# A change to a kernel

A Trainium2 kernel in raw Bass. Each change is traced through the code before it is run; then its result is given, and at the end why.

## The inputs

From the reference program:

~~~python
kernel_name = 'mk_decoder_preln_d2_seqx_r8_04e0b0'
~~~

The reference program's inputs, by name, type and shape:

~~~text
x: float32 [1, 1024, 128]
ctx_768: float32 [1, 6404, 96]
mask_BxS2_bf1: bool [1, 6404]
L0_attn_qkv_w: float32 [384, 128]
L0_attn_q_norm_w: float32 [128]
L0_attn_k_norm_w: float32 [128]
L0_attn_lr_proj_w: float32 [12, 128]
L0_attn_lr_proj_b: float32 [12]
L0_attn_w0: float32 [4, 64, 32]
L0_attn_w1: float32 [4, 32, 64]
L0_attn_w2: float32 [4, 64, 32]
L0_xattn_Wq: float32 [128, 128]
L0_xattn_bq: float32 [128]
L0_xattn_Wk: float32 [96, 128]
L0_xattn_bk: float32 [128]
L0_xattn_Wv: float32 [96, 128]
L0_xattn_bv: float32 [128]
L0_xattn_Wo: float32 [128, 128]
L0_xattn_bo: float32 [128]
L0_ffn_router_w: float32 [160, 128]
L0_ffn_expert_bias: float32 [160]
L0_ffn_w_gate: float32 [160, 64, 128]
L0_ffn_w_down: float32 [160, 128, 64]
L0_ffn_w_gate_shared: float32 [64, 128]
L0_ffn_w_down_shared: float32 [128, 64]
L1_attn_in_proj_w: float32 [128, 512]
L1_attn_conv_w: float32 [256, 4]
L1_attn_conv_b: float32 [256]
L1_attn_x_proj_w: float32 [256, 40]
L1_attn_dt_proj_w: float32 [8, 256]
L1_attn_dt_proj_b: float32 [256]
L1_attn_A_log: float32 [256, 16]
L1_attn_D: float32 [256]
L1_attn_out_proj_w: float32 [256, 128]
L1_attn_ln_g: float32 [128]
L1_attn_ln_b: float32 [128]
L1_xattn_g_norm: float32 [128]
L1_xattn_Wq: float32 [128, 512]
L1_xattn_Wkv: float32 [96, 1024]
L1_xattn_null_kv: float32 [2, 64]
L1_xattn_q_scale: float32 [64]
L1_xattn_k_scale: float32 [64]
L1_xattn_Wo: float32 [512, 128]
L1_xattn_g_out: float32 [128]
L1_ffn_router_gate: float32 [8, 128]
L1_ffn_w_gate: float32 [8, 512, 128]
L1_ffn_router_up: float32 [8, 128]
L1_ffn_w_up: float32 [8, 512, 128]
L1_ffn_router_down: float32 [8, 512]
L1_ffn_w_down: float32 [8, 128, 512]
~~~

## The kernel

This version passes the check below. Parts that the changes do not touch are left out, as marked.

~~~python
import numpy as np
import concourse.bass as bass
from concourse import mybir
from contextlib import ExitStack
P = 128
TOKENS = 1024
TILES = TOKENS // P
D = 128
F32 = mybir.dt.float32
BF16 = mybir.dt.bfloat16
FP16 = mybir.dt.float16
U8 = mybir.dt.uint8
# ... lines 13 to 18 left out
        self.engine, self.semaphore, self.count, self.turn = engine, semaphore, 0, 0
# ... lines 20 to 28 left out
def norm_statistics(nc, step, x, stats, moments, eps, variance):
    for t in range(TILES):
        ins = nc.vector.bn_stats(stats[:, t, :], x[:, t, :])
    step(ins)
    for t in range(TILES):
        ins = nc.vector.bn_aggr(moments[:, t, :], stats[:, t, :])
    step(ins)
    return nc.vector.tensor_scalar(variance, moments[:, :, 1], eps, None, ALU.add)
def norm_apply(nc, x, moments, rstd, out):
    for t in range(TILES):
        ins = nc.vector.tensor_scalar(out[:, t, :], x[:, t, :], moments[:, t, 0:1], rstd[:, t:t + 1],
                                      ALU.subtract, ALU.mult)
    return ins
# ... lines 42 to 77 left out
def opening_stage(nc, k, d):
    with ExitStack() as ctx:
        sb = lambda name, shape, dt=F32: ctx.enter_context(nc.sbuf_tensor("a_" + name, shape, dt))
        ps = lambda name, shape: ctx.enter_context(nc.psum_tensor("a_" + name, shape, F32))
        sem = lambda name: k.semaphore("a_" + name)
        x, ident = k.x, k.ident
# ... lines 84 to 108 left out
        stats, moments = sb("stats", [P, TILES, 6]), sb("moments", [P, TILES, 2])
        var, rstd = sb("var", [P, TILES]), sb("rstd", [P, TILES])
        xn, xnT = sb("xn", [P, TILES, D]), sb("xnT", [P, TOKENS])
# ... lines 112 to 127 left out
        A, bA, M = sb("A", [P, 3, P]), sb("bA", [P, 3, P]), sb("M", [P, 3, P])
        aI = sb("aI", [P, ROUNDS, P])
        wsq, wn, wr, wnew, ninit = [sb(n, [P, 3, DHID]) for n in ("wsq", "wn", "wr", "wnew", "ninit")]
        half, mhalf = sb("half", [P, 3]), sb("mhalf", [P, 16])
        psK, psV, psT = ps("K", [P, 2, 512]), ps("V", [P, 512]), ps("T", [P, 4, P])
        B = [ps(f"b{i}", [P, 512]) for i in range(4)]
        load_c, consts, patched = sem("load_c"), sem("consts"), sem("patched")
        got_ctx = [sem(f"got_ctx{s}") for s in range(2)]
        k1_mm, v1_mm, first_mm, k1_tr = [sem(n) for n in ("k1_mm", "v1_mm", "first_mm", "k1_tr")]
        squared, v1_done, v0_done, k0_done, hi_done = [
            sem(n) for n in ("squared", "v1_done", "v0_done", "k0_done", "hi_done")]
        masked, null_sum, null_root, null_done = [sem(n) for n in ("masked", "null_sum", "null_root", "null_done")]
        summed, rooted, scaled, kn_done, nulled, lo_done, k0_split, split = [
            sem(n) for n in ("summed", "rooted", "scaled", "kn_done", "nulled", "lo_done", "k0_split", "split")]
        st_k0, st_v0, st_v1, st_k1 = [[sem(f"{n}{s}") for s in range(2)] for n in ("st_k0_", "st_v0_", "st_v1_", "st_k1_")]
        x_loaded, load, dve = sem("x_loaded"), sem("load"), sem("dve")
        to_pow, from_pow = sem("to_pow"), sem("from_pow")
        to_sqrt, from_sqrt = sem("to_sqrt"), sem("from_sqrt")
        s_xn, s_xT, s_tr = sem("xn"), sem("xT"), sem("tr")
# ... lines 147 to 154 left out
        s_A, s_Asb, s_A2, s_M, s_XTp, s_Xp = sem("A"), sem("Asb"), sem("A2"), sem("M"), sem("XTp"), sem("Xp")
        s_wsq, s_wtot, s_wnew, s_wT, s_fast = sem("wsq"), sem("wtot"), sem("wnew"), sem("wT"), sem("fast")
        LOADS_C, LOADS = 9, 7
# ... lines 158 to 769 left out
HALF = TOKENS // 2
TILES_IN_TURN = 4
def banks_in_turn(n):
    bank = [i % 3 if i < n - 1 or i % 3 else 1 for i in range(n)]
# ... lines 774 to 777 left out
def xattn0_stage(nc, k, d):
    with ExitStack() as ctx:
        sb = lambda name, shape, dt=F32: ctx.enter_context(nc.sbuf_tensor("x_" + name, shape, dt))
        ps = lambda name, shape: ctx.enter_context(nc.psum_tensor("x_" + name, shape, F32))
        sem = lambda name: k.semaphore("x_" + name)
        x, ident = k.x, k.ident
# ... lines 784 to 790 left out
        stats, moments = sb("stats", [P, TILES, 6]), sb("moments", [P, TILES, 2])
        var, rstd, mhalf = sb("var", [P, TILES]), sb("rstd", [P, TILES]), k.mhalf
        xn, xnT = sb("xn", [P, TILES, D]), sb("xnT", [P, TOKENS])
# ... lines 794 to 799 left out
        copied = sb("copied", [P, 2, 2, CHUNK0], BF16)
# ... lines 801 to 812 left out
        load, consts, dve = sem("load"), sem("consts"), sem("dve")
        to_pow, from_pow = sem("to_pow"), sem("from_pow")
        s_xn, s_tr, s_xT, s_q, s_qf = sem("xn"), sem("tr"), sem("xT"), sem("q"), sem("qf")
# ... lines 816 to 818 left out
        scored, exped, pv = sem("scored"), sem("exped"), sem("pv")
        max_mm, max_done = sem("max_mm"), sem("max_done")
        m_ready, m_tr, m_row, m_placed = sem("m_ready"), sem("m_tr"), sem("m_row"), sem("m_placed")
        o_copied, s_mm, s_copied, inverted, on_done, y_mm, y_done = [
            sem(n) for n in ("o_copied", "s_mm", "s_copied", "inverted", "on_done", "y_mm", "y_done")]
        LOADS = 5
# ... lines 825 to 853 left out
        with nc.Block() as block:
            @block.sync
            def _(sp):
# ... lines 857 to 859 left out
                def load_keys(heads, cols, loaded):
                    for r, part in K_ROWS:
                        src = d.k0_dram[:, part, cols].rearrange("(h f) n -> f h n", f=16)
# ... lines 863 to 873 left out
                for u in range(UNITS):
                    hg, qh = u // 2, u % 2
                    src = lambda part: d.q0_dram[64 * hg:64 * hg + 64, part, HALF * qh:HALF * qh + HALF]\
# ... lines 877 to 918 left out
            def _(e):
# ... lines 920 to 923 left out
                nc.scalar.activation(qf[:], psE[:, 2:4, :].rearrange("p a b -> p (a b)"), ACT.Identity, bias=bq4[:],
                                     scale=0.25)
                nc.scalar.activation(q_parts[:, 0, :], psE[:, 2:4, :].rearrange("p a b -> p (a b)"), ACT.Identity,
                                     bias=bq4[:], scale=0.25).then_inc(s_qf, 1)
# ... lines 928 to 972 left out
            def _(e):
# ... lines 974 to 1008 left out
                def weigh(u, t):
# ... lines 1010 to 1016 left out
                    for j in range(4):
                        ins = T.matmul(psO[32 * j:32 * j + 32, :], values[:, i, 32 * j:32 * j + 32],
                                       probs[:, n % 2, j, :], start=(t == 0), stop=(t == TILES0 - 1),
                                       skip_group_check=True)
# ... lines 1021 to 1028 left out
                def project(u, entry):
                    e.wait_ge(on_done, u + 1)
                    bank = free_banks(entry)[0]
# ... lines 1032 to 1082 left out
            def _(e):
# ... lines 1084 to 1145 left out
                def add_output(u, entry):
                    e.wait_ge(y_mm, u + 1)
                    xs = x[:, 4 * (u % 2):4 * (u % 2) + 4, :].rearrange("p t f -> p (t f)")
# ... lines 1149 to 1151 left out
                def invert(u, part):
# ... lines 1153 to 1155 left out
                    cols = slice(P * part, P * part + P)
# ... lines 1157 to 1190 left out
def moe0_stage(nc, k, d):
    with ExitStack() as ctx:
        sb = lambda name, shape, dt=F32: ctx.enter_context(nc.sbuf_tensor("f_" + name, shape, dt))
        sem = lambda name: k.semaphore("f_" + name)
        B = [ctx.enter_context(nc.psum_tensor(f"f_b{i}", [P, 512], F32)) for i in range(8)]
        x, ident = k.x, k.ident
        router, bias = sb("router", [P, EXPERTS]), sb("bias", [P, EXPERTS])
        shared_g, shared_d = sb("shared_g", [P, INTER0]), sb("shared_d", [INTER0, P])
        stats, moments = sb("stats", [P, TILES, 6]), sb("moments", [P, TILES, 2])
        var, rstd, mhalf = sb("var", [P, TILES]), sb("rstd", [P, TILES]), k.mhalf
        xn, xnT = sb("xn", [P, TILES, D]), sb("xnT", [P, TOKENS])
# ... lines 1202 to 1207 left out
        zero = sb("zero", [1, 512])
# ... lines 1209 to 1214 left out
        load, dve, consts = sem("load"), sem("dve"), sem("consts")
        to_pow, from_pow, s_xn, s_tr, s_xT = sem("to_pow"), sem("from_pow"), sem("xn"), sem("tr"), sem("xT")
        s_logits, s_biased, s_probs = sem("logits"), sem("biased"), sem("probs")
        s_comb, c_tr, c_copied, r_copied, c_stored = [sem(n) for n in ("comb", "c_tr", "c_copied", "r_copied", "c_stored")]
# ... lines 1219 to 1221 left out
        silu_done, hidden_done = sem("silu_done"), sem("hidden_done")
        sh_mm, sh_silu = sem("sh_mm"), sem("sh_silu")
        out_mm, out_copied, out_tr, added = sem("out_mm"), sem("out_copied"), sem("out_tr"), sem("added")
        LOADS = 4
# ... lines 1226 to 1232 left out
        with nc.Block() as block:
            @block.sync
            def _(sp):
# ... lines 1236 to 1240 left out
                for h in range(2):
                    cols = slice(512 * h, 512 * h + 512)
                    sp.wait_ge(c_copied, h + 1)
                    sp.dma_start(d.comb_dram[0:P, cols], combT[:, 0, cols]).then_inc(c_stored, 16)
                    sp.wait_ge(r_copied, h + 1)
                    sp.dma_start(d.comb_dram[P:EXPERTS, cols], combT[0:EXPERTS - P, 1, cols]).then_inc(c_stored, 16)
# ... lines 1247 to 1263 left out
            def _(e):
                nc.gpsimd.memset(zero[:], 0.0).then_inc(consts, 1)
                e.wait_ge(to_pow, 1)
                nc.gpsimd.tensor_tensor(rstd[:], var[:], mhalf[:], ALU.pow).then_inc(from_pow, 1)
            @block.scalar
            def _(e):
                e.sem_inc(silu_done, SILU0)
                for j in range(2):
                    e.wait_ge(s_tr, j + 1)
                    nc.scalar.activation(xnT[:, 512 * j:512 * j + 512], B[j][:], ACT.Copy).then_inc(s_xT, 1)
                e.wait_ge(s_biased, 1)
                nc.scalar.activation(probs[:], logits[:], ACT.Sigmoid).then_inc(s_probs, 1)
                for h in range(2):
                    e.wait_ge(sh_mm, h + 1)
                    nc.scalar.activation(shared_h[:, h, :], B[6 + h][0:INTER0, :], ACT.Silu).then_inc(sh_silu, 1)
                for h in range(2):
                    e.wait_ge(c_tr, 2 * h + 1)
                    nc.scalar.activation(combT[:, 0, 512 * h:512 * h + 512], B[6 + h][:], ACT.Copy).then_inc(c_copied, 1)
                def body(c, n, last):
                    for i in range(ITEMS):
                        e.wait_ge(gate_mm, n + (i + 1))
                        e.wait_ge(hidden_done, n + (i + 1 - ITEM_SLOTS + HID0))
                        nc.scalar.activation(act_out[:, i % ITEM_SLOTS, :], gate_ps[i % ITEM_SLOTS][:], ACT.Silu)\
                            .then_inc(silu_done, 1)
                turns(e, body)
                for h in range(2):
                    e.wait_ge(out_mm, 1)
# ... lines 1291 to 1293 left out
            def _(e):
                T = nc.tensor
                e.wait_ge(s_xn, 1)
                for j in range(2):
                    for t in range(4):
                        ins = T.transpose(B[j][:, P * t:P * t + P], xn[:, 4 * j + t, :], ident[:])
                    ins.then_inc(s_tr, 1)
                e.wait_ge(load, 16 * LOADS)
                e.wait_ge(s_xT, 2)
                for t in range(TILES):
                    T.matmul(B[t][:, 0:EXPERTS], xnT[:, P * t:P * t + P], router[:], start=True, stop=True)\
                        .then_inc(s_logits, 1)
                e.wait_ge(s_biased, 1)
                for h in range(2):
                    T.matmul(B[6 + h][0:INTER0, :], shared_g[:], xnT[:, 512 * h:512 * h + 512], start=True, stop=True)\
                        .then_inc(sh_mm, 1)
                def gate(pair, i, n, loaded):
                    if i % 2 == 0:
                        e.wait_ge(w_loaded[pair], loaded)
                    e.wait_ge(silu_done, n + (i + 1 - ITEM_SLOTS + SILU0))
                    T.matmul(gate_ps[i % ITEM_SLOTS][:], weights[:, pair, 0:P],
                             xnT[:, 512 * (i % 2):512 * (i % 2) + 512], start=True, stop=True).then_inc(gate_mm, 1)
                def down(pair, i, n):
                    e.wait_ge(hidden_done, n + (i + 1 + HID0))
                    T.matmul(out_ps[i % 2][:], weights[:, pair, P:2 * P], hidden[:, i % ITEM_SLOTS, :],
                             start=False, stop=False, skip_group_check=True).then_inc(down_mm, 1)
                gate(0, 0, 0, 16)
                gate(0, 1, 0, 16)
                for h in range(2):
                    e.wait_ge(sh_silu, h + 1)
                    T.matmul(out_ps[h][:], shared_d[:], shared_h[:, h, :], start=True, stop=False,
                             skip_group_check=True)
                for h in range(2):
                    e.wait_ge(s_comb, h + 1)
                    for bank, lo, hi in ((B[6 + h], 0, P), (B[2 + h], P, EXPERTS)):
                        for t in range(4):
                            ins = T.transpose(bank[0:hi - lo, P * t:P * t + P], comb[:, 4 * h + t, lo:hi], ident[:])
                        ins.then_inc(c_tr, 1)
                e.wait_ge(r_copied, 2)
                def body(c, n, last):
                    for i in range(ITEMS):
                        if not last or i + 2 < ITEMS:
# ... lines 1336 to 1338 left out
                e.wait_ge(consts, 1)
                for h in range(2):
                    ins = T.matmul(out_ps[h][:], zero[0:1, 0:P], zero[0:1, :], start=False, stop=True,
                                   skip_group_check=True)
                ins.then_inc(out_mm, 1)
                e.wait_ge(out_copied, 2)
                for t in range(TILES):
                    ins = T.transpose(B[6 + t // 4][:, P * (t % 4):P * (t % 4) + P], outT[:, P * t:P * t + P], ident[:])
                ins.then_inc(out_tr, 1)
            @block.vector
            def _(e):
                V = nc.vector
                step = Steps(e, dve)
                e.sem_inc(hidden_done, HID0)
                e.sem_inc(down_mm, DOWN0)
                norm_statistics(nc, step, x, stats, moments, 1e-5, var[:]).then_inc(to_pow, 1)
                e.wait_ge(from_pow, 1)
                norm_apply(nc, x, moments, rstd, xn).then_inc(s_xn, 1)
                e.wait_ge(load, 16 * LOADS)
                for t in range(TILES):
                    e.wait_ge(s_logits, t + 1)
                    ins = V.tensor_tensor(logits[:, t, :], B[t][:, 0:EXPERTS], bias[:], ALU.add)
# ... lines 1361 to 1372 left out
                for h in range(2):
                    rows = slice(4 * h, 4 * h + 4)
                    step(V.scalar_tensor_tensor(comb[:, rows, :], rest[:, rows, :], 0.0, probs[:, rows, :],
                                                ALU.is_lt, ALU.mult))
                    V.tensor_tensor(comb[:, rows, :], comb[:, rows, :],
                                    tscale[:, rows].unsqueeze(2).to_broadcast([P, 4, EXPERTS]), ALU.mult)\
                        .then_inc(s_comb, 1)
                for h in range(2):
                    e.wait_ge(c_tr, 2 * h + 2)
                    V.tensor_copy(combT[0:EXPERTS - P, 1, 512 * h:512 * h + 512], B[2 + h][0:EXPERTS - P, :])\
                        .then_inc(r_copied, 1)
                def body(c, n, last):
                    for i in range(ITEMS):
                        if i % 2 == 0:
                            e.wait_ge(c_loaded[i // 2], c * 32 + 32)
                        e.wait_ge(silu_done, n + (i + 1 + SILU0))
                        e.wait_ge(down_mm, n + (i + 1 - ITEM_SLOTS + DOWN0))
                        V.tensor_tensor(hidden[:, i % ITEM_SLOTS, :], act_out[:, i % ITEM_SLOTS, :],
                                        spread[:, i // 2, 512 * (i % 2):512 * (i % 2) + 512], ALU.mult)\
                            .then_inc(hidden_done, 1)
                turns(e, body)
                e.wait_ge(out_tr, 1)
                for j in range(2):
                    xs = x[:, 4 * j:4 * j + 4, :].rearrange("p t f -> p (t f)")
                    V.tensor_tensor(xs, xs, B[6 + j][:], ALU.add).then_inc(added, 1)
                e.wait_ge(added, 2)
DIN, STATES, DT_RANK, TAPS = 256, 16, 8, 4
CH = DIN // P
PROJ = DT_RANK + 2 * STATES
def mamba_stage(nc, k, d):
    with ExitStack() as ctx:
        sb = lambda name, shape, dt=F32: ctx.enter_context(nc.sbuf_tensor("ssm_" + name, shape, dt))
        sem = lambda name: k.semaphore("ssm_" + name)
# ... lines 1406 to 1424 stand in the diff
        delta, du = sb("delta", [P, CH, TOKENS]), sb("du", [P, CH, TOKENS])
        a = sb("a", [P, CH, STATES])
        a_neg = sb("a_neg", [P, CH * STATES])
# ... lines 1428 to 1462 stand in the diff
                        for j in range(CH):
                            e.wait_ge(S["scanned"], 4 * m + (2 * s + j + 1 + SCAN0))
                            e.wait_ge(S["y_mm"], 4 * m + (2 * s + j - 3 + Y0))
                            nc.gpsimd.tensor_tensor(read[:, s, j, :], state[:, s, j, :], c_rows[:, s, :], ALU.mult)\
                                .then_inc(S["was_read"], 1)
            @block.scalar
            def _(e):
# ... lines 1470 to 1499 stand in the diff
                        for j in range(CH):
                            e.wait_ge(S["scanned"], 4 * m + (2 * s + j + SCAN0))
                            A(B[1][:], delta[:, j, :], ACT.Exp,
                              scale=a_neg[:, bass.ds(2 * m + (s + STATES * j), 1)]).then_inc(S["decayed"], 1)
                        e.wait_ge(S["c_mm"], 2 * m + (s + 1))
                        e.wait_ge(S["was_read"], 4 * m + (2 * s - 2 + READ0))
                        A(c_rows[:, s, :], B[0][:], ACT.Copy).then_inc(S["c_copied"], 1)
# ... lines 1507 to 1584 stand in the diff
                step = Steps(e, S["dve"])
# ... lines 1586 to 1607 stand in the diff
                                                  ALU.mult, ALU.add)
# ... lines 1609 to 1636 stand in the diff
                        for j in range(CH):
                            e.wait_ge(S["scanned"], 4 * m + (2 * s + j - 1 + SCAN0))
                            V.tensor_tensor(drive[:, j, :], du[:, j, :], B[0][:], ALU.mult).then_inc(S["driven"], 1)
                            e.wait_ge(S["driven"], 4 * m + (2 * s + j + 1 + DRIVEN0))
                            e.wait_ge(S["decayed"], 4 * m + (2 * s + j + 1))
# ... lines 1642 to 1657 stand in the diff
MASKED = -1e4
M_PARTS = 2
MAX_BANKS1 = banks_in_turn(8)
def stable_norm(nc, step, x, out, top, stats, moments, var, rstd, to_pow, wait_pow):
    V = nc.vector
    step(V.tensor_reduce(top[:, 0, :], x[:], AX.X, ALU.max))
    step(V.reciprocal(top[:, 1, :], top[:, 0, :]))
    step(V.tensor_tensor(out[:], x[:], top[:, 1, :].unsqueeze(2).to_broadcast([P, TILES, D]), ALU.mult))
    norm_statistics(nc, step, out, stats, moments, 1e-5, var[:]).then_inc(to_pow, 1)
    wait_pow()
    step(norm_apply(nc, out, moments, rstd, out))
CHUNK0, CHUNKS0 = 496, 13
TILES0 = 51
LOADS_IN_UNIT = 26
QS_ROWS = ((0, 0), (16, 1), (32, 0), (48, 0), (64, 2), (96, 1))
QM_PARTS = (0, 1, 0)
LOWEST = -3e38
def xattn1_stage(nc, k, d):
    with ExitStack() as ctx:
        sb = lambda name, shape, dt=F32: ctx.enter_context(nc.sbuf_tensor("y_" + name, shape, dt))
        ps = lambda name, shape: ctx.enter_context(nc.psum_tensor("y_" + name, shape, F32))
        sem = lambda name: k.semaphore("y_" + name)
        x, ident = k.x, k.ident
        ROWS2 = DH1 + M_PARTS
        ks1 = sb("ks1", [P, 2, 2 * KVP], FP16)
        ks2 = sb("ks2", [ROWS2, 2, 2 * KVP], FP16)
        ks1_by_head, ks2_by_head = [t[:].rearrange("p s (j n) -> p s j n", j=2) for t in (ks1, ks2)]
# ... lines 1685 to 1688 left out
        qsq = ks1[:, 1, 8 * TOKENS:8 * TOKENS + 4 * INNER1].bitcast(F32).rearrange("p (s f) -> p s f", s=2)
        q_parts = ks1[:, 1, 0:8 * TOKENS].rearrange("p (a g n) -> p a g n", a=2, g=4)
        wq, wo = sb("wq", [P, INNER1]), sb("wo", [P, 4, D])
        qscale, kscale, g_norm = sb("qscale", [P, 1]), sb("kscale", [P, 1]), sb("g_norm", [P, 1])
        g_out = sb("g_out", [P, D])
        mask_u8, mask_bias = sb("mask_u8", [P, KVT], U8), sb("mask_bias", [P, KVT])
        stats, moments = sb("stats", [P, TILES, 6]), sb("moments", [P, TILES, 2])
        var, rstd, mhalf = sb("var", [P, TILES]), sb("rstd", [P, TILES]), k.mhalf
        top, scale = sb("top", [P, TILES]), sb("scale", [P, TILES])
        xn, xnT = sb("xn", [P, TILES, D]), sb("xnT", [P, TOKENS])
# ... lines 1699 to 1701 left out
        zero, ones = sb("zero", [P, 512], BF16), sb("ones", [P, DH1])
        maxima = sb("maxima", [P, 2, 2, 4, KEY_TURNS])
        running = sb("running", [P, 2, 2, 2, 512], BF16)
        copied = sb("copied", [P, 2, 2 * 512], BF16)
# ... lines 1706 to 1708 left out
        o_sb, recip = xnT[:, 0:512], xnT[:, 512:1024]
        ysum = sb("ysum", [P, TILES, D])
# ... lines 1711 to 1714 left out
        names = ("load consts dve to_pow from_pow xn tr xT wq_done q_mm squared summed rooted q_done q_tr hi_done "
                 "lo_done q_first q_rest ones_in scored exped pv max_mm max_done spare_mm spare_copied merged "
                 "summed_v m_ready m_tr m_row m_placed "
                 "o_mm o_copied s_mm inverted on_done y_mm y_done").split()
        S = {n: sem(n) for n in names}
        k_loaded = [sem(f"k_loaded{s}") for s in range(2)]
        v_loaded = [sem(f"v_loaded{s}") for s in range(2)]
        LOADS = 9
# ... lines 1723 to 1728 left out
        def turns(engine, body, first, last):
            for c in range(first):
                body(c)
            with engine.Fori(first, KEY_TURNS - last) as c:
                body(c)
            for c in range(KEY_TURNS - last, KEY_TURNS):
# ... lines 1735 to 1747 left out
        with nc.Block() as block:
            @block.sync
            def _(sp):
                column = lambda v: v.rearrange("(f o) -> f o", o=1)
                for dst, src in ((g_norm[:], column(d.x1_g)), (wq[:], d.x1_wq), (wo[:], d.x1_wo),
                                 (qscale[0:DH1, :], column(d.x1_qs)), (qscale[DH1:P, :], column(d.x1_qs)),
                                 (kscale[0:DH1, :], column(d.x1_ks)), (kscale[DH1:P, :], column(d.x1_ks)),
                                 (g_out[:], d.x1_gout.partition_broadcast(P)), (mask_u8[:], d.mask_sums)):
                    sp.dma_start(dst, src).then_inc(S["load"], 16)
                def load_keys(pair, at, n):
                    slot = pair % 2
                    for part in range(2):
                        src = d.k1_dram[:, part, pair, bass.ds(at, n)].rearrange("(j f) n -> f j n", j=2)
                        for j in range(2):
                            r = DH1 * (part ^ j)
                            sp.dma_start(ks1_by_head[r:r + DH1, slot, j, bass.ds(at, n)], src[:, j, :])\
                                .then_inc(k_loaded[slot], 16)
                        if part == 0:
                            sp.dma_start(ks2_by_head[0:DH1, slot, :, bass.ds(at, n)], src).then_inc(k_loaded[slot], 16)
                load_keys(0, 0, KVP)
                sp.dma_start(ks2[DH1:ROWS2, :, :],
                             d.x1_ones.unsqueeze(1).to_broadcast([M_PARTS, 2, 2 * KVP])).then_inc(S["ones_in"], 16)
                for g in range(4):
                    sp.wait_ge(S["lo_done"], g + 1)
                    placed = S["q_rest"] if g else S["q_first"]
                    for j in range(2):
                        rows = slice(DH1 * j, DH1 * j + DH1)
                        src = lambda part: q_parts[rows, part, g, :].rearrange("p (b n) -> p b n", b=2)
                        sp.dma_start(qa[0:DH1, 2 * g:2 * g + 2, j, :], src(0)).then_inc(placed, 16)
                        sp.dma_start(qa[DH1:P, 2 * g:2 * g + 2, j, :], src(0)).then_inc(placed, 16)
                        sp.dma_start(qb[0:DH1, 2 * g:2 * g + 2, j, :], src(1)).then_inc(placed, 16)
# ... lines 1779 to 1803 left out
            def _(e):
                G = nc.gpsimd
                G.memset(zero[:], 0.0).then_inc(S["consts"], 1)
                G.memset(ones[:], 1.0).then_inc(S["consts"], 1)
                G.memset(maxima[:], LOWEST).then_inc(S["consts"], 1)
                e.wait_ge(S["consts"], 3)
                def power(n):
                    e.wait_ge(S["to_pow"], n)
                    G.tensor_tensor(rstd[:], var[:], mhalf[:], ALU.pow).then_inc(S["from_pow"], 1)
# ... lines 1813 to 1815 left out
            def _(e):
                A = nc.scalar.activation
                A(qroot[:, 0:1], ident[:, 0:1], ACT.Sqrt).then_inc(S["rooted"], 1)
# ... lines 1819 to 1889 left out
            def _(e):
# ... lines 1891 to 1921 left out
                def first(u, c, g):
# ... lines 1923 to 1947 left out
                def weigh(u, c, n, i):
# ... lines 1949 to 1951 left out
                    for j in range(2):
                        ins = T.matmul(psO[u % 2][DH1 * j:DH1 * j + DH1, :], values[:, i, DH1 * j:DH1 * j + DH1],
                                       probs[:, i, 512 * j:512 * j + 512], start=False, stop=False,
                                       skip_group_check=True)
# ... lines 1956 to 1967 left out
                def sum_rows(u):
                    e.wait_ge(S["o_copied"], u + 1)
                    e.wait_ge(S["summed_v"], KVT * (u + 1) + SUM0)
                    for j in range(2):
                        ins = T.matmul(psO[u % 2][DH1 * j:DH1 * j + DH1, :], ones[:],
                                       acc[:, u % 2, 512 * j:512 * j + 512], start=True, stop=True,
                                       skip_group_check=True)
# ... lines 1975 to 2033 left out
            def _(e):
# ... lines 2035 to 2050 left out
                V.tensor_scalar(var[:], top[:], 1e-5, None, ALU.add).then_inc(S["to_pow"], 1)
# ... lines 2052 to 2119 left out
                def invert(u, part):
                    e.wait_ge(S["s_mm"], u + 1)
                    cols = slice(P * part, P * part + P)
# ... lines 2123 to 2160 left out
                        V.tensor_scalar(var[:, mine], scale[:, mine], 1e-5, None, ALU.add).then_inc(S["to_pow"], 1)
# ... lines 2162 to 2219 left out
def moe1_stage(nc, k, d):
    with ExitStack() as ctx:
        sb = lambda name, shape, dt=F32: ctx.enter_context(nc.sbuf_tensor("g_" + name, shape, dt))
        sem = lambda name: k.semaphore("g_" + name)
        B = [ctx.enter_context(nc.psum_tensor(f"g_b{i}", [P, 512], F32)) for i in range(8)]
        x, ident = k.x, k.ident
# ... lines 2226 to 2229 left out
        stats, moments = sb("stats", [P, TILES, 6]), sb("moments", [P, TILES, 2])
        var, rstd, mhalf = sb("var", [P, TILES]), sb("rstd", [P, TILES]), k.mhalf
        xn, xnT = sb("xn", [P, TILES, D]), sb("xnT", [P, TOKENS])
# ... lines 2233 to 2241 left out
        xT = sb("xT", [P, P])
# ... lines 2243 to 2248 left out
        S = {n: sem(n) for n in names}
        LOADS = 3
# ... lines 2251 to 2280 left out
                nc.gpsimd.tensor_tensor(rstd[:], var[:], mhalf[:], ALU.pow).then_inc(S["from_pow"], 1)
# ... lines 2282 to 2440 left out
        self.ident = stack.enter_context(nc.sbuf_tensor("ident_sb", [P, P], F32))
        self.mhalf = stack.enter_context(nc.sbuf_tensor("mhalf", [P, TILES], F32))
# ... lines 2443 to 2516 left out
    sel = np.zeros((3, PROJ, 2 * STATES, P), f32)
# ... lines 2518 to 2547 left out
~~~

## The check

Each version is built for the chip and then run in the instruction-level simulator with its race detector on. The run must end, and the outputs must be finite and agree with the reference within bounds. A version can fail by a data race, a semaphore race, a deadlock, NaN or inf, wrong values, a read of memory that it has not written, or a refusal by the build. The simulator fills memory that was never written with NaN and refuses most reads of bytes that still belong to an earlier tile.

## Change 1, to the kernel above

~~~diff
--- before.py
+++ after.py
@@ -1406,19 +1406,21 @@
         B = [ctx.enter_context(nc.psum_tensor(f"m_b{i}", [P, TOKENS], F32)) for i in range(4)]
         x, ident = k.x, k.ident
         in_proj, out_proj = sb("in_proj", [P, 2 * DIN]), sb("out_proj", [P, CH, D])
+        in_scaled, in_bias = sb("in_scaled", [P, 2 * DIN]), sb("in_bias", [P, 4])
         conv_w, conv_b = sb("conv_w", [P, CH, TAPS]), sb("conv_b", [P, CH])
         x_proj, dt_proj, dt_b = sb("x_proj", [P, CH, PROJ]), sb("dt_proj", [DT_RANK, DIN]), sb("dt_b", [P, CH])
         a_log, skip = sb("a_log", [P, CH, STATES]), sb("skip", [P, CH])
-        ln_g, ln_b = sb("ln_g", [P, D]), sb("ln_b", [P, D])
+        ln_g, ln_b = sb("ln_g", [P, 1]), sb("ln_b", [P, 1])
         sel = sb("sel", [3 * PROJ, 2 * STATES * P], BF16)
         stats, moments = sb("stats", [P, TILES, 6]), sb("moments", [P, TILES, 2])
-        var, rstd, mhalf = sb("var", [P, TILES]), sb("rstd", [P, TILES]), k.mhalf
+        var, rstd, mhalf = sb("var", [P, TILES]), sb("rstd", [P, 2, TILES]), k.mhalf
+        ratio, scale = sb("ratio", [P, TILES]), sb("scale", [P, TILES])
         xl, xn, xnT = sb("xl", [P, TILES, D]), sb("xn", [P, TILES, D]), sb("xnT", [P, TOKENS])
         upad = sb("upad", [P, CH, TOKENS + TAPS - 1])
         conv = [sb(f"conv{i}", [P, CH, TOKENS]) for i in range(2)]
         u, zs = sb("u", [P, CH, TOKENS]), sb("zs", [P, CH, TOKENS])
-        dbc = sb("dbc", [PROJ, TOKENS])
-        dbc_r = sb("dbc_r", [PROJ, TOKENS])
+        dbc = sb("dbc", [DT_RANK, TOKENS])
+        neg_ident = sb("neg_ident", [PROJ, PROJ], BF16)
         dbc_parts = sb("dbc_parts", [PROJ, 3, TOKENS], BF16)
         stack = sb("stack", [3 * PROJ, TOKENS], BF16)
         z, en, eu, et = sb("z", [P, CH, TOKENS]), sb("en", [P, CH, TOKENS]), sb("eu", [P, CH, TOKENS]), sb("et", [P, CH, TOKENS])
@@ -1428,35 +1430,35 @@
         drive = sb("drive", [P, CH, TOKENS])
         state, read = sb("state", [P, 2, CH, TOKENS]), sb("read", [P, 2, CH, TOKENS])
         c_rows = sb("c_rows", [P, 2, TOKENS])
-        zero = sb("zero", [1, 512])
-        names = ("load consts dve to_pow from_pow xn tr xT xz copied conv_done silu_done dbc_mm dbc_done hi_done "
-                 "split stacked dt_mm z_done neg exped one lned inved soft a_exp a_done b_mm c_mm c_copied decayed driven "
-                 "scanned was_read y_mm y_open y_all gated out_mm added").split()
+        names = ("load load_in load_sel consts dve to_pow from_pow scaled_in bias_mm biased xn tr xT xz copied conv_done "
+                 "silu_done dbc_mm dbc_done reduced split stacked dt_mm z_done neg exped one lned inved soft driver a_exp "
+                 "a_done b_mm c_mm c_copied decayed driven scanned was_read y_mm y_all gated out_mm added").split()
         S = {n: sem(n) for n in names}
-        LOADS = 12
+        LOADS_IN, LOADS = 3, 8
         DRIVEN0, READ0, Y0, SCAN0, C0 = 2, 4, 4, 2, 1
         with nc.Block() as block:
             @block.sync
             def _(sp):
-                for dst, src in ((in_proj[:], d.m_in_proj), (out_proj[:], d.m_out_proj), (conv_w[:], d.m_conv_w),
-                                 (conv_b[:], d.m_conv_b), (x_proj[:], d.m_x_proj), (dt_proj[:], d.m_dt_proj),
-                                 (dt_b[:], d.m_dt_b), (a_log[:], d.m_a_log), (skip[:], d.m_d),
-                                 (ln_g[:], d.m_ln_g.partition_broadcast(P)), (ln_b[:], d.m_ln_b.partition_broadcast(P)),
-                                 (sel[:], d.m_sel)):
+                column = lambda v: v.rearrange("(f o) -> f o", o=1)
+                for dst, src in ((in_proj[:], d.m_in_proj), (ln_g[:], column(d.m_ln_g)), (ln_b[:], column(d.m_ln_b))):
+                    sp.dma_start(dst, src).then_inc(S["load_in"], 16)
+                for dst, src in ((conv_w[:], d.m_conv_w), (conv_b[:], d.m_conv_b), (a_log[:], d.m_a_log),
+                                 (x_proj[:], d.m_x_proj), (dt_proj[:], d.m_dt_proj), (dt_b[:], d.m_dt_b),
+                                 (skip[:], d.m_d), (out_proj[:], d.m_out_proj)):
                     sp.dma_start(dst, src).then_inc(S["load"], 16)
-                sp.wait_ge(S["split"], 1)
+                sp.dma_start(sel[:], d.m_sel).then_inc(S["load_sel"], 16)
                 for part in range(3):
+                    sp.wait_ge(S["split"], part + 1)
                     sp.dma_start(stack[PROJ * part:PROJ * part + PROJ, :], dbc_parts[:, part, :]).then_inc(S["stacked"], 16)
                 sp.wait_ge(S["stacked"], 48)
             @block.gpsimd
             def _(e):
-                nc.gpsimd.memset(upad[:, :, 0:TAPS - 1], 0.0).then_inc(S["consts"], 1)
-                e.wait_ge(S["consts"], 1)
-                nc.gpsimd.memset(zero[:], 0.0).then_inc(S["consts"], 1)
-                e.wait_ge(S["consts"], 2)
                 for n in range(2):
                     e.wait_ge(S["to_pow"], n + 1)
-                    nc.gpsimd.tensor_tensor(rstd[:], var[:], mhalf[:], ALU.pow).then_inc(S["from_pow"], 1)
+                    nc.gpsimd.tensor_tensor(rstd[:, n, :], (var, ratio)[n][:], mhalf[:], ALU.pow)\
+                        .then_inc(S["from_pow"], 1)
+                e.wait_ge(S["from_pow"], 2)
+                nc.gpsimd.memset(upad[:, :, 0:TAPS - 1], 0.0).then_inc(S["consts"], 1)
                 with e.Fori(0, STATES // 2) as m:
                     for s in range(2):
                         e.wait_ge(S["c_copied"], 2 * m + (s + 1 + C0))
@@ -1470,30 +1472,35 @@
                 A = nc.scalar.activation
                 e.wait_ge(S["load"], 16 * LOADS)
                 A(a[:], a_log[:], ACT.Exp).then_inc(S["a_exp"], 1)
-                e.wait_ge(S["tr"], 1)
-                A(xnT[:], B[0][:], ACT.Copy).then_inc(S["xT"], 1)
+                for h in range(2):
+                    e.wait_ge(S["tr"], h + 1)
+                    cols = slice(512 * h, 512 * h + 512)
+                    A(xnT[:, cols], B[0][:, cols], ACT.Copy).then_inc(S["xT"], 1)
+                e.wait_ge(S["biased"], 1)
                 for j in range(CH):
                     e.wait_ge(S["xz"], j + 1)
-                    A(upad[:, j, TAPS - 1:], B[1 + j][:], ACT.Copy).then_inc(S["copied"], 1)
+                    A(upad[:, j, TAPS - 1:], B[1 + j][:], ACT.Identity, bias=in_bias[:, j:j + 1]).then_inc(S["copied"], 1)
                 for j in range(CH):
                     e.wait_ge(S["xz"], 3 + j)
-                    A(zs[:, j, :], B[3 if j == 0 else 0][:], ACT.Silu).then_inc(S["copied"], 1)
-                e.wait_ge(S["conv_done"], 1)
-                A(u[:], conv[1][:], ACT.Silu).then_inc(S["silu_done"], 1)
+                    A(zs[:, j, :], B[3 if j == 0 else 0][:], ACT.Silu, bias=in_bias[:, 2 + j:3 + j]).then_inc(S["copied"], 1)
+                for j in range(CH):
+                    e.wait_ge(S["conv_done"], j + 1)
+                    A(u[:, j, :], conv[1][:, j, :], ACT.Silu).then_inc(S["silu_done"], 1)
                 e.wait_ge(S["dbc_mm"], 1)
-                A(dbc[:], B[0][0:PROJ, :], ACT.Copy).then_inc(S["dbc_done"], 1)
-                A(dbc_parts[:, 0, :], B[0][0:PROJ, :], ACT.Copy).then_inc(S["hi_done"], 1)
+                A(dbc[:], B[0][0:DT_RANK, :], ACT.Copy).then_inc(S["dbc_done"], 1)
                 for j in range(CH):
                     e.wait_ge(S["dt_mm"], j + 1)
-                    ins = A(z[:, j, :], B[1 + j][:], ACT.Identity, bias=dt_b[:, j:j + 1])
-                ins.then_inc(S["z_done"], 1)
-                e.wait_ge(S["neg"], 1)
-                A(en[:], et[:], ACT.Exp).then_inc(S["exped"], 1)
-                e.wait_ge(S["one"], 1)
-                A(delta[:], eu[:], ACT.Ln).then_inc(S["lned"], 1)
-                e.wait_ge(S["lned"], 1)
-                A(du[:], delta[:], ACT.Exp, scale=-1.0).then_inc(S["inved"], 1)
-                e.wait_ge(S["soft"], 1)
+                    A(z[:, j, :], B[1 + j][:], ACT.Identity, bias=dt_b[:, j:j + 1]).then_inc(S["z_done"], 1)
+                for j in range(CH):
+                    e.wait_ge(S["neg"], j + 1)
+                    A(en[:, j, :], et[:, j, :], ACT.Exp).then_inc(S["exped"], 1)
+                for j in range(CH):
+                    e.wait_ge(S["one"], j + 1)
+                    A(delta[:, j, :], eu[:, j, :], ACT.Ln).then_inc(S["lned"], 1)
+                for j in range(CH):
+                    e.wait_ge(S["lned"], j + 1)
+                    A(du[:, j, :], delta[:, j, :], ACT.Exp, scale=-1.0).then_inc(S["inved"], 1)
+                e.wait_ge(S["soft"], CH)
                 e.sem_inc(S["c_copied"], C0)
                 with e.Fori(0, STATES // 2) as m:
                     for s in range(2):
@@ -1507,78 +1514,89 @@
             @block.tensor
             def _(e):
                 T = nc.tensor
-                e.wait_ge(S["load"], 16 * LOADS)
-                e.wait_ge(S["xn"], 1)
-                for t in range(TILES):
-                    ins = T.transpose(B[0][:, P * t:P * t + P], xn[:, t, :], ident[:])
-                ins.then_inc(S["tr"], 1)
-                e.wait_ge(S["xT"], 1)
+                e.wait_ge(S["load_in"], 16 * LOADS_IN)
+                for c in range(4):
+                    ins = T.matmul(B[3][:, c:c + 1], in_proj[:, P * c:P * c + P], ln_b[:], start=True, stop=True)
+                ins.then_inc(S["bias_mm"], 1)
+                for h in range(2):
+                    e.wait_ge(S["xn"], h + 1)
+                    for t in range(4 * h, 4 * h + 4):
+                        ins = T.transpose(B[0][:, P * t:P * t + P], xn[:, t, :], ident[:])
+                    ins.then_inc(S["tr"], 1)
+                e.wait_ge(S["scaled_in"], 1)
+                e.wait_ge(S["biased"], 1)
                 for c, bank in enumerate((1, 2, 3, 0)):
                     for h in range(2):
-                        ins = T.matmul(B[bank][:, 512 * h:512 * h + 512], in_proj[:, P * c:P * c + P],
+                        if c == 0:
+                            e.wait_ge(S["xT"], h + 1)
+                        ins = T.matmul(B[bank][:, 512 * h:512 * h + 512], in_scaled[:, P * c:P * c + P],
                                        xnT[:, 512 * h:512 * h + 512], start=True, stop=True)
                     ins.then_inc(S["xz"], 1)
-                e.wait_ge(S["silu_done"], 1)
-                for h in range(2):
-                    for j in range(CH):
+                e.wait_ge(S["load"], 16 * LOADS)
+                for j in range(CH):
+                    e.wait_ge(S["silu_done"], j + 1)
+                    for h in range(2):
                         ins = T.matmul(B[0][0:PROJ, 512 * h:512 * h + 512], x_proj[:, j, :],
-                                       u[:, j, 512 * h:512 * h + 512], start=(j == 0), stop=(j == CH - 1))
+                                       u[:, j, 512 * h:512 * h + 512], start=(j == 0), stop=False, skip_group_check=True)
                 ins.then_inc(S["dbc_mm"], 1)
                 e.wait_ge(S["dbc_done"], 1)
                 for j in range(CH):
                     for h in range(2):
                         ins = T.matmul(B[1 + j][:, 512 * h:512 * h + 512], dt_proj[:, P * j:P * j + P],
-                                       dbc[0:DT_RANK, 512 * h:512 * h + 512], start=True, stop=True)
+                                       dbc[:, 512 * h:512 * h + 512], start=True, stop=True)
                     ins.then_inc(S["dt_mm"], 1)
+                for part in range(2):
+                    e.wait_ge(S["split"], part + 1)
+                    for h in range(2):
+                        ins = T.matmul(B[0][0:PROJ, 512 * h:512 * h + 512], neg_ident[:],
+                                       dbc_parts[:, part, 512 * h:512 * h + 512], start=False, stop=(part == 1),
+                                       skip_group_check=True)
+                    ins.then_inc(S["reduced"], 1)
                 e.wait_ge(S["stacked"], 48)
-                e.wait_ge(S["hi_done"], 1)
-                e.wait_ge(S["z_done"], 1)
-                e.wait_ge(S["consts"], 2)
-                for j in range(CH):
-                    for h in range(2):
-                        T.matmul(B[2 + j][:, 512 * h:512 * h + 512], zero[:, 0:P], zero[:], start=True, stop=False,
-                                 skip_group_check=True)
+                e.wait_ge(S["load_sel"], 16)
+                e.wait_ge(S["split"], 3)
+                e.wait_ge(S["z_done"], CH)
                 def spread(bank, row):
                     for h in range(2):
                         ins = T.matmul(B[bank][:, 512 * h:512 * h + 512], sel[:, bass.ds(row * P, P)],
                                        stack[:, 512 * h:512 * h + 512], start=True, stop=True)
                     return ins
-                def add_reads(n, s):
+                def add_reads(n, s, first=False, last=False):
                     for j in range(CH):
                         e.wait_ge(S["was_read"], 2 * n + (j + 1 + READ0))
                         for h in range(2):
                             ins = T.matmul(B[2 + j][:, 512 * h:512 * h + 512], ident[:],
-                                           read[:, s, j, 512 * h:512 * h + 512], start=False, stop=False,
+                                           read[:, s, j, 512 * h:512 * h + 512], start=first, stop=last,
                                            skip_group_check=True)
-                        ins.then_inc(S["y_mm"], 1)
+                        ins.then_inc(S["y_all"] if last else S["y_mm"], 1)
                 def spread_c(n):
                     e.wait_ge(S["driven"], 2 * n + (2 + DRIVEN0))
                     spread(0, n + STATES).then_inc(S["c_mm"], 1)
                 def spread_b(n):
                     e.wait_ge(S["c_copied"], n + C0)
                     spread(0, n).then_inc(S["b_mm"], 1)
+                def next_state(n, s, first=False):
+                    spread_c(n + 1)
+                    spread_b(n + 2)
+                    add_reads(n, s, first)
                 spread(0, 0).then_inc(S["b_mm"], 1)
                 spread_c(0)
                 spread_b(1)
-                with e.Fori(0, STATES // 2 - 1) as m:
+                next_state(0, 0, first=True)
+                next_state(1, 1)
+                with e.Fori(1, STATES // 2 - 1) as m:
                     for s in range(2):
-                        spread_c(2 * m + (s + 1))
-                        spread_b(2 * m + (s + 2))
-                        add_reads(2 * m + s, s)
+                        next_state(2 * m + s, s)
                 spread_c(STATES - 1)
-                for n in (STATES - 2, STATES - 1):
-                    add_reads(n, n % 2)
-                for j in range(CH):
-                    for h in range(2):
-                        ins = T.matmul(B[2 + j][:, 512 * h:512 * h + 512], zero[:, 0:P], zero[:], start=False,
-                                       stop=True, skip_group_check=True)
-                ins.then_inc(S["y_all"], 1)
-                e.wait_ge(S["gated"], 1)
-                for t in range(TILES):
-                    for j in range(CH):
-                        ins = T.matmul(B[0][:, P * t:P * t + P], conv[1][:, j, P * t:P * t + P], out_proj[:, j, :],
-                                       start=(j == 0), stop=(j == CH - 1))
-                ins.then_inc(S["out_mm"], 1)
+                add_reads(STATES - 2, 0)
+                add_reads(STATES - 1, 1, last=True)
+                for h in range(2):
+                    e.wait_ge(S["gated"], h + 1)
+                    for t in range(4 * h, 4 * h + 4):
+                        for j in range(CH):
+                            ins = T.matmul(B[0][:, P * t:P * t + P], conv[1][:, j, P * t:P * t + P], out_proj[:, j, :],
+                                           start=(j == 0), stop=(j == CH - 1))
+                    ins.then_inc(S["out_mm"], 1)
             @block.vector
             def _(e):
                 V = nc.vector
@@ -1586,22 +1604,31 @@
                 for name, start in (("driven", DRIVEN0), ("was_read", READ0), ("y_mm", Y0), ("scanned", SCAN0)):
                     e.sem_inc(S[name], start)
                 norm_statistics(nc, step, x, stats, moments, 1e-5, var[:]).then_inc(S["to_pow"], 1)
+                V.tensor_scalar(neg_ident[:], ident[0:PROJ, 0:PROJ], -1.0, None, ALU.mult)
+                e.wait_ge(S["load_in"], 16 * LOADS_IN)
+                V.tensor_scalar(in_scaled[:], in_proj[:], ln_g[:], None, ALU.mult).then_inc(S["scaled_in"], 1)
                 e.wait_ge(S["from_pow"], 1)
-                step(norm_apply(nc, x, moments, rstd, xl))
-                norm_statistics(nc, step, xl, stats, moments, 1e-5, var[:]).then_inc(S["to_pow"], 1)
+                step(V.tensor_tensor(ratio[:], moments[:, :, 1], rstd[:, 0, :], ALU.mult))
+                step(V.tensor_tensor(ratio[:], ratio[:], rstd[:, 0, :], ALU.mult))
+                step(V.tensor_scalar(ratio[:], ratio[:], 1e-5, None, ALU.add))
+                e.sem_inc(S["to_pow"], 1)
+                e.wait_ge(S["bias_mm"], 1)
+                V.tensor_copy(in_bias[:], B[3][:, 0:4]).then_inc(S["biased"], 1)
                 e.wait_ge(S["from_pow"], 2)
-                step(norm_apply(nc, xl, moments, rstd, xn))
-                e.wait_ge(S["load"], 16 * LOADS)
-                step(V.tensor_tensor(xn[:], xn[:], ln_g[:].unsqueeze(1).to_broadcast([P, TILES, D]), ALU.mult))
-                V.tensor_tensor(xn[:], xn[:], ln_b[:].unsqueeze(1).to_broadcast([P, TILES, D]), ALU.add)\
-                    .then_inc(S["xn"], 1)
+                step(V.tensor_tensor(scale[:], rstd[:, 0, :], rstd[:, 1, :], ALU.mult))
+                for t in range(TILES):
+                    ins = V.tensor_scalar(xn[:, t, :], x[:, t, :], moments[:, t, 0:1], scale[:, t:t + 1],
+                                          ALU.subtract, ALU.mult)
+                    if t % 4 == 3:
+                        ins.then_inc(S["xn"], 1)
+                step(norm_apply(nc, x, moments, rstd[:, 0, :], xl))
+                step(V.tensor_tensor(x[:], x[:], xl[:], ALU.add))
                 e.wait_ge(S["a_exp"], 1)
                 step(V.tensor_scalar(a_neg[:], a[:].rearrange("p c n -> p (c n)"), -1.0, None, ALU.mult))
-                step(V.tensor_tensor(x[:], x[:], xl[:], ALU.add))
-                e.wait_ge(S["copied"], CH)
                 e.wait_ge(S["consts"], 1)
-                for tap in range(TAPS):
-                    for j in range(CH):
+                for j in range(CH):
+                    e.wait_ge(S["copied"], j + 1)
+                    for tap in range(TAPS):
                         src = upad[:, j, tap:tap + TOKENS]
                         if tap == 0:
                             ins = V.tensor_scalar(conv[0][:, j, :], src, conv_w[:, j, 0:1], conv_b[:, j:j + 1],
@@ -1609,28 +1636,37 @@
                         else:
                             ins = V.scalar_tensor_tensor(conv[tap % 2][:, j, :], src, conv_w[:, j, tap:tap + 1],
                                                          conv[(tap + 1) % 2][:, j, :], ALU.mult, ALU.add)
-                    if tap < TAPS - 1:
-                        step(ins)
-                    else:
-                        ins.then_inc(S["conv_done"], 1)
-                e.wait_ge(S["hi_done"], 1)
-                step(V.tensor_tensor(dbc_r[:], dbc[:], dbc_parts[:, 0, :], ALU.subtract))
-                step(V.tensor_copy(dbc_parts[:, 1, :], dbc_r[:]))
-                e.wait_ge(S["dt_mm"], CH)
-                step(V.tensor_tensor(dbc[:], dbc_r[:], dbc_parts[:, 1, :], ALU.subtract))
-                V.tensor_copy(dbc_parts[:, 2, :], dbc[:]).then_inc(S["split"], 1)
-                e.wait_ge(S["z_done"], 1)
-                V.scalar_tensor_tensor(et[:], z[:], -1.0, z[:], ALU.mult, ALU.min).then_inc(S["neg"], 1)
-                e.wait_ge(S["exped"], 1)
-                V.tensor_scalar(eu[:], en[:], 1.0, None, ALU.add).then_inc(S["one"], 1)
-                e.wait_ge(S["one"], 1)
-                step(V.scalar_tensor_tensor(et[:], eu[:], -1.0, en[:], ALU.add, ALU.subtract))
-                e.wait_ge(S["inved"], 1)
-                step(V.tensor_tensor(et[:], et[:], du[:], ALU.mult))
-                step(V.tensor_tensor(et[:], delta[:], et[:], ALU.subtract))
-                V.scalar_tensor_tensor(delta[:], z[:], 0.0, et[:], ALU.max, ALU.add).then_inc(S["soft"], 1)
-                e.wait_ge(S["soft"], 1)
-                step(V.tensor_tensor(du[:], delta[:], u[:], ALU.mult))
+                        if tap < TAPS - 1:
+                            step(ins)
+                    ins.then_inc(S["conv_done"], 1)
+                e.wait_ge(S["dbc_mm"], 1)
+                for part in range(3):
+                    if part:
+                        e.wait_ge(S["reduced"], part)
+                    V.tensor_copy(dbc_parts[:, part, :], B[0][0:PROJ, :]).then_inc(S["split"], 1)
+                for j in range(CH):
+                    e.wait_ge(S["z_done"], j + 1)
+                    V.scalar_tensor_tensor(et[:, j, :], z[:, j, :], -1.0, z[:, j, :], ALU.mult, ALU.min)\
+                        .then_inc(S["neg"], 1)
+                for j in range(CH):
+                    e.wait_ge(S["exped"], j + 1)
+                    V.tensor_scalar(eu[:, j, :], en[:, j, :], 1.0, None, ALU.add).then_inc(S["one"], 1)
+                for j in range(CH):
+                    e.wait_ge(S["one"], j + 1)
+                    V.scalar_tensor_tensor(et[:, j, :], eu[:, j, :], -1.0, en[:, j, :], ALU.add, ALU.subtract)\
+                        .then_inc(S["a_done"], 1)
+                for j in range(CH):
+                    e.wait_ge(S["lned"], j + 1)
+                    V.scalar_tensor_tensor(z[:, j, :], z[:, j, :], 0.0, delta[:, j, :], ALU.max, ALU.add)\
+                        .then_inc(S["a_done"], 1)
+                for j in range(CH):
+                    e.wait_ge(S["inved"], j + 1)
+                    e.wait_ge(S["a_done"], CH + j + 1)
+                    step(V.tensor_tensor(et[:, j, :], et[:, j, :], du[:, j, :], ALU.mult))
+                    V.tensor_tensor(delta[:, j, :], z[:, j, :], et[:, j, :], ALU.subtract).then_inc(S["soft"], 1)
+                    e.wait_ge(S["soft"], j + 1)
+                    ins = V.tensor_tensor(du[:, j, :], delta[:, j, :], u[:, j, :], ALU.mult)
+                    step(ins)
                 with e.Fori(0, STATES // 2) as m:
                     for s in range(2):
                         e.wait_ge(S["b_mm"], 2 * m + (s + 1))
@@ -1642,16 +1678,20 @@
                             e.wait_ge(S["was_read"], 4 * m + (2 * s + j - 3 + READ0))
                             V.tensor_tensor_scan(state[:, s, j, :], B[1][:], drive[:, j, :], 0.0, ALU.mult,
                                                  ALU.add).then_inc(S["scanned"], 1)
-                e.wait_ge(S["y_all"], 1)
                 for j in range(CH):
+                    e.wait_ge(S["y_all"], j + 1)
                     ins = V.scalar_tensor_tensor(conv[0][:, j, :], u[:, j, :], skip[:, j:j + 1], B[2 + j][:],
                                                  ALU.mult, ALU.add)
                 step(ins)
-                V.tensor_tensor(conv[1][:], conv[0][:], zs[:], ALU.mult).then_inc(S["gated"], 1)
-                e.wait_ge(S["out_mm"], 1)
-                xs = x[:].rearrange("p t f -> p (t f)")
-                V.tensor_tensor(xs, xs, B[0][:], ALU.add).then_inc(S["added"], 1)
-                e.wait_ge(S["added"], 1)
+                for h in range(2):
+                    cols = slice(512 * h, 512 * h + 512)
+                    V.tensor_tensor(conv[1][:, :, cols], conv[0][:, :, cols], zs[:, :, cols], ALU.mult)\
+                        .then_inc(S["gated"], 1)
+                for h in range(2):
+                    e.wait_ge(S["out_mm"], h + 1)
+                    xs = x[:, 4 * h:4 * h + 4, :].rearrange("p t f -> p (t f)")
+                    V.tensor_tensor(xs, xs, B[0][:, 512 * h:512 * h + 512], ALU.add).then_inc(S["added"], 1)
+                e.wait_ge(S["added"], 2)
 HEADS1, DH1 = 8, 64
 INNER1 = HEADS1 * DH1
 SCALE1 = 8.0
~~~

### Trace

1. Inventory, in diff order.
 - Allocations: `in_scaled`, `in_bias`, `ratio`, `scale` and `neg_ident` (bf16, 40x40) are added. `ln_g`/`ln_b` become [P,1], `rstd` becomes [P,2,8], `dbc` has 8 rows, and `dbc_r` and `zero` go.
 - Semaphores: `load_in`, `load_sel`, `scaled_in`, `bias_mm`, `biased`, `reduced` and `driver` are new. `hi_done` and `y_open` go. `LOADS_IN, LOADS = 3, 8`.
 - Sync: loads are split, and the stack DMAs wait on `split` per part.
 - GpSimd: powers write `rstd[:, n, :]`, then comes the upad memset.
 - Scalar: B[0] is read in halves, biases are fused into the copies, and the softplus runs per `j`.
 - Tensor: bias matmuls in B[3], transposes in halves, `neg_ident` matmuls into open B[0], `start=first`/`stop=last` on B[2], B[3], and `y_all` twice.
 - Vector: second norm by algebra, conv per channel, PSUM split, softplus per `j`, tail in halves.

2. Loads. `load_in` gets 3x16=48 and is waited at 48. `load` has eight pairs (conv_w, conv_b, a_log, x_proj, dt_proj, dt_b, skip, out_proj), waited at 128. `load_sel` is waited at 16. Only full totals are waited on, as the Trainium skill's DMA page requires. Vector lost its own `load` wait, yet it reads conv_w. Scalar waits for 128 before the `a_exp` increment, and Vector passes `e.wait_ge(S["a_exp"], 1)` before the convolution. Tensor has its own wait before x_proj. Ordered.

3. Norm algebra. The old xl has zero mean and variance var·r0². `ratio` = moments·r0·r0 + 1e-5, r1 = ratio^-0.5, `scale` = r0·r1. That is the same function. Could GpSimd read `ratio` early? `e.sem_inc(S["to_pow"], 1)` is a sequencer increment, but the preceding `step(...)` has to wait for its instruction. The body of Steps is left out; its existing use between dependent operations shows that role. The first `to_pow` value was consumed before `from_pow` 1, so value 2 is unambiguous. The two powers write disjoint rows, and `scale` is computed after `from_pow` 2.

4. Affine fold. `in_scaled` multiplies row k by ln_g[k]. The bias matmul gives sum over k of in_proj[k,128c+m]·ln_b[k] in column c. Columns 0,1 feed upad and 2,3 feed zs, matching `in_bias[:, 2 + j:3 + j]`. Each start=True clears bits only, not data, so columns 0..2 survive. Vector copies after `bias_mm`, and Tensor waits `biased` before B[3] is rewritten at c=2. The upad padding stays zero.

5. Input path. `xn` is incremented at t=3 and t=7. Transposes of h=0 fill the first bank of B[0]; during h=1 Scalar reads that first bank while Tensor writes the second. Different banks. For c=0, waits `xT` 1 and 2 guard both halves, so c=3 into B[0] comes after both reads. `scaled_in` is waited first.

6. upad and conv. The memset touches columns 0..2, Scalar columns 3 and up; Vector waits `consts` 1 and `copied` j+1. Taps 0,1,2,3 write conv 0,1,0,1 with a step after each of the first three. Tap 3 increments `conv_done` j+1, and Scalar reads conv[1][j]. Channel 1 uses other bytes.

7. x_proj and split. j=0 starts both banks, j=1 accumulates, then `dbc_mm`. Vector copies part 0. Tensor waits `dbc_done`, then `split` 1, adds -hi, and `reduced` becomes 1; Vector copies part 1, Tensor adds -mid, `reduced` is 2, Vector copies part 2. `split` reaches 1,2,3, and each PSUM write alternates with a read by semaphore. Bits stay set, so start=False adds. `neg_ident` was written by Vector long before any `split` increment, from `ident[0:PROJ, 0:PROJ]`. Both operands are bf16.

8. Is a read before stop legal? The first two copies read with stop=False. The Trainium skill's PSUM page allows a synchronised read of a partial sum and says that last_mm has no effect. The matmuls carry `skip_group_check=True`. Whether the simulator objects to such a read cannot be settled from the printed lines; this is a residual risk.

9. After `dbc_mm` both Scalar (`A(dbc[:], B[0][0:DT_RANK, :]`) and Vector (`dbc_parts[:, 0, :]`) read B[0], with nothing between them. The PSUM page counts Scalar-read against Vector-read on one bank and quadrant as a collision on silicon. Two reads are no data hazard in value terms, and a detector keyed on a write would not report them. Real chip hazard, uncertain check result. The Tensor write that follows is ordered after both, by `dbc_done` and `split`.

10. Sync and the scan prologue. The DMA of part p waits `split` p+1; `stacked` is waited at 48. Tensor enters the spreads after `split` 3 and `z_done` 2, so B[0] and B[2] are free. B[3] was read for zs by Scalar before `silu_done`.

11. Softplus, j=0 then 1. `et` is rewritten after `exped`, which proves Scalar read it, and after `one`, which covers eu. `a_done` counts et as 1,2 and z as 3,4; the wait is CH+j+1 = 3, 4. It covers both. Delta is overwritten after `inved` j+1, so Scalar's read is over, and after `a_done`, so Vector's own read is over. z' = max(z,0)+ln, then minus et·du: the same sum as before. `soft` j+1 precedes du. Scalar waits `soft` 2.

12. State loop. next_state(0), next_state(1), Fori 1..6 cover n=0..13; spread_c reaches 14, spread_b 15. Then spread_c(15), add_reads 14 and 15. start=True only at n=0 on each of four banks. `y_mm` totals 4+30=34; GpSimd's last wait (m=7,s=1,j=1) is 28+2+1-3+4=32. Enough without the last two increments, which go to `y_all` 1 and 2, waited at j+1.

13. Tail. The conv[0] step covers both channels. `gated` h+1 frees columns 512h on, and t=4h..4h+3 write bank h of B[0]. Its last c_rows read precedes via `c_copied` and `was_read`. Vector adds half 0 while Tensor may write the other bank. `added` ends at 2. `driver` has no user.

14. Space. in_scaled adds 2 KiB; dbc_r frees 4 KiB, zero 2 KiB and the ln pair about 1 KiB, so space shrinks. No cycle of waits was found: Tensor's `dt_mm` comes before its `split` waits, and Vector's split needs only `dbc_mm` and `reduced`.

15. Weighing. No unordered write, short count or uninitialised read was found. The riskiest accesses are the shared reads of B[0] and the read of an open group; writes there are closed by `e.wait_ge(S["dbc_done"], 1)`, `split` and `reduced`. A bank-conflict report on the two reads would be the likeliest failure. The forecast is a pass.

Verdict before the run: it passes the check (chance of passing: 77 in 100).

### Result

The version failed with a data race.

~~~text
PsumBankConflict: PSUM bank conflict (core 0): Activation READ(m_b0) and the earlier DVE READ(m_b0) both use PSUM bank 0, partitions 0-31, and nothing orders them: the earlier instruction is DVE instruction #1634 and engine Activation is only synchronized with DVE instructions through #1633.
Prior Instruction I-12719 : DVE TensorCopy wait:S[ssm_dbc_mm]>=1 out=[dt.bfloat16@ssm_dbc_parts_set:[[3072, 40], [1, 1024]]] in=[dt.float32@m_b0_set:[[1024, 40], [1, 1024]]]  update:S[ssm_split]++1
Current Instruction I-12359 : ACT Activation wait:S[ssm_dbc_mm]>=1 out=[dt.float32@ssm_dbc_set:[[1024, 8], [1, 1024]]] in=[dt.float32@m_b0_set:[[1024, 8], [1, 1024]], 0, 1, 0] func=ActivationFunctionType.Copy  update:S[ssm_dbc_done]++1
~~~

## Trying a fix

Step 9 found this. Activation I-12359 is `A(dbc[:], B[0][0:DT_RANK, :]`; DVE I-12719, instruction #1634, is the part 0 copy. Both wait only on `ssm_dbc_mm`>=1 and read bank 0, partitions 0-31. A repair can order them; `dbc_done` already signals that the Activation read has ended.

~~~diff
--- before.py
+++ after.py
@@ -1640,5 +1640,5 @@
                             step(ins)
                     ins.then_inc(S["conv_done"], 1)
-                e.wait_ge(S["dbc_mm"], 1)
+                e.wait_ge(S["dbc_done"], 1)
                 for part in range(3):
                     if part:
~~~

Vector's first read of `B[0]` now follows Scalar's completed read, and so `dbc_mm` as well; both banks of `B[0]` are covered. Scalar's read waits only on `dbc_mm`, so no cycle arises, and no count or allocation changes. Scalar's later reads touch `B[1]` and `B[2]`. The remaining risk is a later fault that the stop hid, such as an objection to an open group or an error in the final values; the other printed orders look sound. Chance of passing: 88 in 100.

The patched version passed the check.

The pass confirms that the single changed wait cures the fault; the patched version was not run on a chip. The overlap given up is the one that may not happen. Making Scalar wait for `split` 1 before its `dbc` copy would order the pair too. The forecast's "Scalar's later reads touch `B[1]` and `B[2]`" is false: `A(c_rows[:, s, :], B[0][:], ACT.Copy)` reads `B[0]`, behind `split` 3 through Tensor.

## Why change 1 failed

The Trainium skill's page "PSUM — Partial Sum Buffer" decides: two engines may not touch one bank and quadrant unordered, reads against reads included. Before the change Scalar made both reads of B[0] at this point, and Vector subtracted from the SBUF tile `dbc` after `hi_done`.

On a chip the run would be harmed if the reads overlap: the page reports `PSUM_COLLISION`, status 1004, and mostly wrong read data. This kernel was not run on one.

The trace in hindsight. Step 9 found the exact pair, cited the collision rule and called it a real chip hazard, then discounted it for the check: "a detector keyed on a write would not report them". Nothing printed supports such a detector. Its "Two reads are no data hazard in value terms" is false as well, since colliding readers mostly get wrong data. In this check a PSUM bank conflict counts as a data race.

Step 15's "No unordered write" leaves out the unordered pair of reads. The step named a bank-conflict report as the likeliest failure and still forecast a pass, and that weighing was wrong.

Step 8's doubt about reading an open group is not a fault here: the patched version still copies parts 0 and 1 before `stop=(part == 1)` completes the group, and it passed.

The `y_mm` recount of 34 against 32 in step 12 holds.

To carry over. When a change gives a second engine any access to a PSUM bank, here a direct read in place of an SBUF copy, check that the two engines' accesses to each bank and quadrant are ordered, even if both are reads. Two waits on the same producer's semaphore do not order the readers with each other.
